# A change to a kernel

A Trainium2 kernel in raw Bass. Each change is traced through the code before it is run; then its result is given, and at the end why.

## The inputs

From the reference program:

~~~python
kernel_name = 'mk_early_fusion_d1_tok_img1024_r4_8d2848'
~~~

The reference program's inputs, by name, type and shape:

~~~text
x: float32 [16, 3, 96, 96]
txt: float32 [16, 128, 256]
L0_tok_W: float32 [768, 256]
L0_tok_b: float32 [256]
L0_tok_cls_token: float32 [1, 1, 256]
L0_attn_W_qkv: float32 [768, 256]
L0_attn_W_o: float32 [256, 256]
L0_ffn_router_w: float32 [256, 8]
L0_ffn_w1: float32 [8, 256, 1024]
L0_ffn_b1: float32 [8, 1024]
L0_ffn_w2: float32 [8, 1024, 256]
L0_ffn_b2: float32 [8, 256]
L0_ffn_gamma: float32 [8, 256]
L0_ffn_beta: float32 [8, 256]
~~~

## The kernel

This version passes the check below. Parts that the changes do not touch are left out, as marked.

~~~python
from collections import namedtuple
from contextlib import ExitStack
import numpy as np
import concourse.bass as bass
from concourse import mybir
F32 = mybir.dt.float32
F16 = mybir.dt.float16
BF16 = mybir.dt.bfloat16
I32 = mybir.dt.int32
U32 = mybir.dt.uint32
ALU = mybir.AluOpType
ACT = mybir.ActivationFunctionType
AX = mybir.AxisListType
P = 128
NB, CH, IMG, PATCH = 16, 3, 96, 16
# ... lines 16 to 21 left out
S = 1 + NPATCH + TXT
# ... lines 23 to 29 left out
N = NB * S
# ... lines 31 to 34 left out
NS = E + 1
NP = (UNITS - E) // 2
# ... lines 37 to 82 left out
def stage_attention(nc, a, wts):
    W1H, W1L, W2H, W2L = wts
    with ExitStack() as ctx:
# ... lines 86 to 131 left out
        x2T = sb("x2T", [P, KD, 2 * P], F32)
        HR = sb("HR", [P, 2, D], F32)
        st2 = sb("st2", [P, 2, 6], F32)
        mv2 = sb("mv2", [P, 2, 2], F32)
        rs2 = sb("rs2", [P, 2, 1], F32)
        nm2 = sb("nm2", [P, 2, 1], F32)
        nb2 = sb("nb2", [P, 2, 1], F32)
        XR = sb("XR", [P, 2, 2, XROW], F32)
        m8 = sb("m8", [P, 2, 8], F32)
        i8 = sb("i8", [P, 2, 8], U32)
        idf = sb("idf", [P, 2, 2], F32)
        df = sb("df", [P, 2, 1], F32)
        ed = sb("ed", [P, 2, 1], F32)
        e1 = sb("e1", [P, 2, 1], F32)
        onehot = sb("onehot", [P, 2, 2, E], F32)
        cnt = sb("cnt", [P, 2, E], BF16)
        run = sb("run", [P, E], BF16)
        bases = sb("bases", [P, E], BF16)
        prod = sb("prod", [P, 2, 2, E], F32)
        slotf = sb("slotf", [P, 2, 2], F32)
        slotu = sb("slotu", [P, 2, 2], U32)
        stg = a["stage"][:, :].rearrange("p (a f) -> p a f", a=2)
        v = setup_views(a["stage"])
        cum, took, tf, ntf, gap = v.cum, v.took, v.tf, v.ntf, v.gap
        ctot, zf, zg, ge, gp, ni, tc_, table, ends = v.ctot, v.zf, v.zg, v.ge, v.gp, v.ni, v.tc, v.table, v.ends
        pads = v.pad.rearrange("p (h c) -> p h c", h=2)
        small = PT[:, :, :, :].rearrange("p a j t -> p (a j t)")
        wq32 = small[:, 0:3 * D * KD].rearrange("p (k f) -> p k f", k=KD)
        wo32 = small[:, 3 * D * KD:4 * D * KD].rearrange("p (k f) -> p k f", k=KD)
        room = W2L[:, :, :].rearrange("p a d -> p (a d)").bitcast(F32)
        TOK = NB * NPATCH
        tok_tiles = [(t * P, min(P, TOK - t * P)) for t in range(-(-TOK // P))]
        cut = np.cumsum([0, KP * TOK, KP * D, D, len(tok_tiles) * D]).tolist()
        pt = room[:, cut[0]:cut[1]].rearrange("p (k n) -> p k n", k=KP)
        pw = room[:, cut[1]:cut[2]].rearrange("p (k d) -> p k d", k=KP)
        pb = room[:, cut[2]:cut[3]]
        emb = room[:, cut[3]:cut[4]].rearrange("p (t d) -> p t d", d=D)
        A6 = ps("A6", [P, 512])
        A7 = ps("A7", [P, 512])
        AQ = ps("AQ", [P, 2, 512])
        AS = [ps("AS0", [P, 512]), ps("AS1", [P, 512])]
        AT = [ps("AT0", [P, 512]), ps("AT1", [P, 512])]
        LG, RK = (A6[:, w:w + 2 * E].rearrange("p (a e) -> p a e", a=2) for w in (2 * E, 0))
        acc = [bank[:, 0:D] for bank in (A7, AS[0], AS[1], AT[0], AT[1])]
        EARLY = P // NPATCH
        names = ("tokw_in tokb_in emb_mm emb_ok pe_out const_in qwo_in h_in hr_in w1st w2st cleared ready wcv w1hi w2hi w1lo w2lo "
                 "ve1_ok rsp1 rs1_ok xn_ok xT_ps xh_ok xl_ok qk_ps v_ps v_ok rt_ok rope_ok hi_ok lo_ok "
                 "xs_ps rows_in qk_in s_ps s_max mt_ps mt_ok mrow st_ps exp_ok sel_ok sum_ps pv_ps rc_ok on_ok "
                 "oh_ok ol_ok pj_ps h2_ok h2_out gate_step ve2_ok rsp2 rs2_ok x2_ok x2b_ok x2t_ps x2t_ok "
                 "lg_ps df_ok ed_ok cnt_ok rk_ps slot_ok row_ok scattered norm_step route_step place_step norm_step2 c_in cleared_tab setup_step ends_ok tab pads").split()
        s = {n: sem(n) for n in names}
        patch_in = [sem(f"patch_in{k}") for k in range(KP)]
        block = ctx.enter_context(nc.Block())
        def await_(eng, name, value):
            if isinstance(value, int) and value <= 0:
                return
# ... lines 188 to 193 stand in the diff
            for b in range(NB + 4):
                one(b, b % 2)
        CONSTS = [(ident, "ident"), (ident_b, "ident_b"), (minus_h, "minus_h"), (mask_m, "mask_m"), (mask_t, "mask_t"),
                  (cosT, "cosT"), (sinT, "sinT"), (upper, "upper"), (bases, "bases"), (ones_b, "ones_b"), (route_c, "route_c")]
        @block.sync
        def _(sp):
            for k in range(KP):
                sp.dma_start(pt[:, k, :], a["patch_t"][k * P:(k + 1) * P, :]).then_inc(patch_in[k], 16)
            for t, n in CONSTS:
                dst = t[:].bitcast(mybir.dt.uint16) if t.dtype == BF16 else t[:]
                sp.dma_start(dst, a[n]).then_inc(s["const_in"], 16)
            sp.dma_start(rw[:, :, :], a["router"].rearrange("(k p) e -> p k e", p=P)).then_inc(s["const_in"], 16)
            txt = a["txt"].rearrange("b t d -> (b t) d")
            def load_text(dst, b, landed):
                sp.dma_start(dst[0:1, 0, :], a["cls"].rearrange("a b d -> (a b) d")).then_inc(landed, 16)
                sp.dma_start(dst[HEAD:P, 0, :], txt[bass.ds(b * TXT, P - HEAD), :]).then_inc(landed, 16)
                sp.dma_start(dst[0:TAIL, 1, :], txt[bass.ds(b * TXT + P - HEAD, TAIL), :]).then_inc(landed, 16)
            def load_patches(dst, b, landed):
                if dst is H and b < EARLY:
                    src = emb[b * NPATCH:(b + 1) * NPATCH, 0, :]
                else:
                    src = a["pe_rows"][bass.ds(b * NPATCH, NPATCH), :]
                sp.dma_start(dst[1:HEAD, 0, :], src).then_inc(landed, 16)
            def load_rows(dst, b, landed):
                load_patches(dst, b, landed)
                load_text(dst, b, landed)
            def store_patches(tiles):
                for t in tiles:
                    r0, n = tok_tiles[t]
                    sp.wait_ge(s["emb_ok"], t + 1)
                    sp.dma_start(a["pe_rows"][r0:r0 + n, :], emb[0:n, t, :]).then_inc(s["pe_out"], 16)
            def spread_one(dst, slot, src, q):
                for two in range(2):
                    sp.dma_start(dst[2 * slot + two:P:8, :, 0:S], src[:, two, q, :]).then_inc(s["qk_in"], 16)
            def spread_keys(b):
                keys = KA[:, b % 3]
                sp.wait_ge(s["hi_ok"], b + 1)
                await_(sp, "st_ps", 8 * (b - 2))
                spread_one(keys, 0, qkh, 1)
                spread_one(keys, 2, qkh, 1)
            def spread_keys_low(b):
                sp.wait_ge(s["lo_ok"], b + 1)
                spread_one(KA[:, b % 3], 1, qkl, 1)
            def spread_queries(b, par):
                queries = QA[:, par]
                await_(sp, "st_ps", 8 * (b - 1))
                spread_one(queries, 0, qkh, 0)
                spread_one(queries, 1, qkh, 0)
                spread_one(queries, 2, qkl, 0)
            def move_maxima(b, par):
                sp.wait_ge(s["mt_ok"], 2 * b + 2)
                rows = QA[6:71:64, par]
                sp.dma_start(rows[:, :, 0:P], mT_m[:, par, :]).then_inc(s["mrow"], 16)
                for g in range(2):
                    sp.dma_start(rows[:, 4 * g:4 * g + 4, P:S],
                                 mT_t[:, par, 64 * g:64 * g + TAIL]).then_inc(s["mrow"], 16)
            def store_h2(b):
                sp.wait_ge(s["h2_ok"], b + 1)
                rows = rows_of(b)
                sp.dma_start(a["out"][bass.ds(b * S, P), :], rows[:, 0, :]).then_inc(s["h2_out"], 16)
                sp.dma_start(a["out"][bass.ds(b * S + P, TAIL), :], rows[0:TAIL, 1, :]).then_inc(s["h2_out"], 16)
            def load_setup():
                sp.wait_ge(s["w1lo"], NB)
                sp.wait_ge(s["w2lo"], NB)
                for dst, n in ((v.tc, "tile_c"), (v.ident, "ident"), (v.b1s, "b1_t"), (v.pad, "pad")):
                    sp.dma_start(dst, a[n]).then_inc(s["c_in"], 16)
            def store_first_pad():
                sp.wait_ge(s["c_in"], 16 * 4)
                sp.dma_start(two_halves(a["slots"][E * REG:E * REG + TR, :]), pads).then_inc(s["pads"], 16)
            sp.wait_ge(s["cleared"], 1)
            load_text(H, 0, s["h_in"])
            sp.wait_ge(s["emb_ok"], 1)
            load_patches(H, 0, s["h_in"])
            for third in range(3):
                sp.dma_start(KA[6:71:64, third, :, 0:S], a["ones_row"]).then_inc(s["rows_in"], 16)
            await_(sp, "xn_ok", 1)
            load_rows(H, 1, s["h_in"])
            store_patches(range(3))
# ... lines 272 to 278 stand in the diff
                if there(b - 3) and b - 3 < NB - 1:
                    await_(sp, "x2_ok", b - 3)
                    await_(sp, "h2_out", 32 * (b - 3))
                    load_rows(HR, b - 3, s["hr_in"])
                if there(b):
                    spread_keys_low(b)
                    spread_queries(b, par)
                if there(b - 1):
                    move_maxima(b - 1, 1 - par)
                if there(b - 3):
                    store_h2(b - 3)
                if b == 0:
                    store_patches(range(3, len(tok_tiles)))
                if b == 1:
                    sp.wait_ge(s["pe_out"], 16 * len(tok_tiles))
                if there(b + 2) and there(b):
                    await_(sp, "xn_ok", b + 2)
                    load_rows(H, b + 2, s["h_in"])
            rounds(sp, one)
            sp.wait_ge(s["ends_ok"], 1)
            store_pads(nc, sp, range(E // 2), a, pads, ends, s["pads"])
            sp.wait_ge(s["h2_out"], 32 * NB)
            sp.wait_ge(s["pads"], 16 * (E + 1))
        @block.gpsimd
        def _(pool):
            nc.gpsimd.memset(H[:, 1, :], 0.0)
            nc.gpsimd.memset(HR[:, 1, :], 0.0)
            nc.gpsimd.memset(ohl[:, :, :, S:2 * P], 0.0)
            nc.gpsimd.memset(VZ[:, :, :, 0:NH:2, DK:2 * DK], 0.0)
            nc.gpsimd.memset(VZ[:, :, :, 1:NH:2, 0:DK], 0.0)
            for odd in range(2):
                nc.gpsimd.memset(onesZ[:, odd, odd * DK:(odd + 1) * DK], 1.0)
                nc.gpsimd.memset(onesZ[:, odd, (1 - odd) * DK:(2 - odd) * DK], 0.0)
            nc.gpsimd.memset(run[:, :], 0.0)
            nc.gpsimd.memset(mhalf[:, :, :], -0.5)
            nc.gpsimd.memset(minus[:, :, :], -1.0)
            nc.gpsimd.memset(PTt[:, :, :, :], 0.0)
            nc.gpsimd.memset(mT_m[:, :, :], 0.0)
            nc.gpsimd.memset(mT_t[:, :, :], 0.0)
            nc.gpsimd.memset(QA[:, :, :, :], 0.0)
            nc.gpsimd.memset(KA[:, :, :, :], 0.0).then_inc(s["cleared"], 1)
            pool.wait_ge(s["cleared"], 1)
            def rsqrt(mv, rs, nm, nb, which, b):
                pool.wait_ge(s["ve" + which + "_ok"], b + 1)
                nc.gpsimd.tensor_tensor(rs[:, :, :], rs[:, :, :], mhalf[:, :, :], ALU.pow).then_inc(s["rsp" + which], 1)
                pool.wait_ge(s["rsp" + which], b + 1)
                nc.gpsimd.tensor_tensor(nb[:, :, :], nm[:, :, :], rs[:, :, :], ALU.mult).then_inc(s["rs" + which + "_ok"], 1)
            def rope(b):
                pool.wait_ge(s["rt_ok"], 2 * b + 2)
                nc.gpsimd.tensor_tensor(rc[:, 0], rc[:, 0], rsn[:, 1], ALU.subtract)
                nc.gpsimd.tensor_tensor(rc[:, 1], rc[:, 1], rsn[:, 0], ALU.add).then_inc(s["rope_ok"], 1)
            def lows(b):
                pool.wait_ge(s["hi_ok"], b + 1)
                await_(pool, "qk_in", 192 * b)
                nc.gpsimd.tensor_tensor(qkl[:, :, :, :], rc[:, :, :, :], qkh[:, :, :, :], ALU.subtract).then_inc(s["lo_ok"], 1)
            def select(b, units):
                for u in units:
# ... lines 336 to 373 left out
            def one(b, par):
# ... lines 375 to 390 left out
                if there(b - 3) and b - 3 == NB - 1:
# ... lines 392 to 394 left out
                if there(b - 3) and b - 3 < NB - 1:
# ... lines 396 to 399 left out
            pool.wait_ge(s["scattered"], 64 * NB)
        @block.scalar
        def _(act):
# ... lines 403 to 418 left out
            def x2_apply(b):
                act.wait_ge(s["rs2_ok"], b + 1)
                await_(act, "x2b_ok", b)
                await_(act, "xT_ps", min(b + 5, NB))
# ... lines 423 to 431 left out
            def v_copy(b, par):
                act.wait_ge(s["v_ps"], b + 1)
                v = A6[:, :].rearrange("p (a h d) -> p a h d", a=2, h=NH)
                for odd in range(2):
                    nc.scalar.activation(VZ[:, par, :, odd:NH:2, odd * DK:(odd + 1) * DK], v[:, :, odd:NH:2, :],
                                         ACT.Copy, scale=1.0 / WSCALE).then_inc(s["v_ok"], 1)
            def highs(b):
                act.wait_ge(s["rope_ok"], b + 1)
                await_(act, "qk_in", 192 * b)
                nc.scalar.activation(qkh[:, :, :, :], rc[:, :, :, :], ACT.Copy).then_inc(s["hi_ok"], 1)
            def exps(b, r):
                if r == 0:
                    await_(act, "pv_ps", b)
                for odd in range(2):
                    act.wait_ge(s["st_ps"], 8 * b + 2 * r + odd + 1)
                    if r < 3:
                        a0, n = ST_UNITS[r]
                        nc.scalar.activation(PT[:, odd, a0:a0 + n, :],
                                             AT[odd][:, 0:n * S].rearrange("p (j t) -> p j t", j=n),
                                             ACT.Exp, scale=DK ** -0.5).then_inc(s["exp_ok"], 1)
                    else:
                        nc.scalar.activation(PTt[0:TAIL, odd, :, :],
                                             AT[odd][0:TAIL, 0:PAIRS * TAIL].rearrange("p (j t) -> p j t", j=PAIRS),
                                             ACT.Exp, scale=DK ** -0.5).then_inc(s["exp_ok"], 1)
            def load_w1(b):
                await_(act, "w1lo", b)
                act.dma_start(stg[:, 0, :].rearrange("p (a f) -> p a f", a=1),
                             a["w1"].rearrange("e (k p) f -> p (e k) f", p=P)[:, bass.ds(b, 1), :]).then_inc(s["w1st"], 16)
            def load_w2(b):
                await_(act, "w2lo", b)
                act.dma_start(stg[:, 1, :].rearrange("p (a f) -> p a f", a=4),
                             a["w2"].rearrange("e (k p) f -> p (e k) f", p=P)[:, bass.ds(b * 4, 4), :]).then_inc(s["w2st"], 16)
            def w_high(b, which):
                n, high, landed, done = ((1, W1H, "w1st", "w1hi"), (4, W2H, "w2st", "w2hi"))[which]
                act.wait_ge(s[landed], 16 * b + 16)
                nc.scalar.activation(high[:, bass.ds(b * n, n), :], stg[:, which, :].rearrange("p (a f) -> p a f", a=n),
                                     ACT.Copy, scale=WSCALE).then_inc(s[done], 1)
            def o_high(b):
                act.wait_ge(s["on_ok"], b + 1)
                await_(act, "pj_ps", b)
                nc.scalar.activation(oh[:, :, 0:S], oT[:, :, :], ACT.Copy).then_inc(s["oh_ok"], 1)
            def x2_turned(b):
                act.wait_ge(s["x2t_ps"], b + 1)
                nc.scalar.activation(x2T[:, :, :], A7[:, :].rearrange("p (k t) -> p k t", k=KD), ACT.Copy).then_inc(s["x2t_ok"], 1)
            def x2_copy(b):
                act.wait_ge(s["x2_ok"], b + 1)
                await_(act, "scattered", 64 * b)
                twice = xn[:, :, :].rearrange("p a (c d) -> p a c d", c=1).to_broadcast([P, 2, 2, D])
                nc.scalar.activation(XR[:, :, :, 0:D], twice, ACT.Copy).then_inc(s["x2b_ok"], 1)
            def gate_exp(b):
                act.wait_ge(s["df_ok"], b + 1)
                nc.scalar.activation(ed[:, :, :], df[:, :, :], ACT.Exp).then_inc(s["ed_ok"], 1)
            def one(b, par):
                if there(b - 4):
                    x2_apply(b - 4)
                if there(b - 3):
# ... lines 488 to 496 stand in the diff
                    x2_turned(b - 4)
                if there(b):
                    highs(b)
                if there(b - 2):
                    exps(b - 2, 1)
                    exps(b - 2, 2)
# ... lines 503 to 518 stand in the diff
            x_high(0, 0)
            x_low(0, 0)
            load_w1(0)
            load_w2(0)
            act.wait_ge(s["wcv"], 4)
            rounds(act, one)
            act.wait_ge(s["c_in"], 16 * 4)
            act.wait_ge(s["ends_ok"], 1)
            store_pads(nc, act, range(E // 2, E), a, pads, ends, s["pads"])
        @block.vector
        def _(dve):
            def embed(tiles):
                for t in tiles:
                    n = tok_tiles[t][1]
                    dve.wait_ge(s["emb_mm"], t + 1)
                    nc.vector.tensor_tensor(emb[0:n, t, :], acc[t][0:n, :], pb[0:n, :], ALU.add).then_inc(s["emb_ok"], 1)
            def low_weights():
                dve.wait_ge(s["wcv"], 2)
                nc.vector.scalar_tensor_tensor(out=wq_l[:, :, :], in0=wq32, scalar=WSCALE, in1=wq_h[:, :, :],
                                               op0=ALU.mult, op1=ALU.subtract).then_inc(s["wcv"], 1)
                nc.vector.scalar_tensor_tensor(out=wo_l[:, :, :], in0=wo32, scalar=WSCALE, in1=wo_h[:, :, :],
                                               op0=ALU.mult, op1=ALU.subtract).then_inc(s["wcv"], 1)
            dve.wait_ge(s["tokb_in"], 16)
            dve.wait_ge(s["cleared"], 1)
            embed(range(1))
            def stats(link, src, st, mv, nm, ve):
                for half in range(2):
                    ins = nc.vector.bn_stats(st[:, half, :], src[:, half, :])
                link(ins, alone=True)
                for half in range(2):
                    ins = nc.vector.bn_aggr(mv[:, half, :], st[:, half, :])
                link(ins)
                nc.vector.tensor_scalar(nm[:, :, :], mv[:, :, 0:1], -1.0, None, ALU.mult)
                return nc.vector.tensor_scalar(ve[:, :, :], mv[:, :, 1:2], LN1_EPS, None, ALU.add)
            def norm1_stats(b):
                link = Chain(dve, s["norm_step"], 2 * b, s["cleared"])
                dve.wait_ge(s["h_in"], 64 * b + 64)
                await_(dve, "xn_ok", b)
                stats(link, H, st1, mv1, nm1, rs1).then_inc(s["ve1_ok"], 1)
            def rotate(b):
                dve.wait_ge(s["qk_ps"], b + 1)
                await_(dve, "lo_ok", b)
                for dst, table in ((rc, cosT), (rsn, sinT)):
                    if dst is rsn:
                        await_(dve, "qk_in", 192 * b)
                    nc.vector.tensor_tensor(dst[:, :, :, :], AQ[:, :, 0:2 * S].rearrange("p a (q t) -> p a q t", q=2),
                                            table[:, :].rearrange("p (o q t) -> p o q t", o=1, q=1).to_broadcast([P, 2, 2, S]),
                                            ALU.mult).then_inc(s["rt_ok"], 1)
            def maxima(b, r):
                for odd in range(2):
                    dve.wait_ge(s["s_ps"], 8 * b + 2 * r + odd + 1)
                    if r < 2:
                        nc.vector.tensor_reduce(mx_m[:, odd, 4 * r:4 * r + 4],
                                                AS[odd][:, :].rearrange("p (j t) -> p j t", j=4), AX.X, ALU.max).then_inc(s["s_max"], 1)
                    else:
                        a0, n, gap = TAIL_UNITS[r - 2]
                        nc.vector.tensor_reduce(mx_t[:, odd * 4 + a0:odd * 4 + a0 + n],
                                                AS[odd][:, 0:n * S].rearrange("p (j t) -> p j t", j=n), AX.X, ALU.max).then_inc(s["s_max"], 1)
            def maxima_turned(b, par):
                dve.wait_ge(s["mt_ps"], b + 1)
                nc.vector.scalar_tensor_tensor(out=mT_m[:, par, :], in0=AS[0][0:2 * PAIRS, 0:P], scalar=-1.0 / MSCALE,
                                               in1=mT_m[:, par, :], op0=ALU.mult, op1=ALU.add).then_inc(s["mt_ok"], 1)
                nc.vector.scalar_tensor_tensor(out=mT_t[:, par, :], in0=AS[0][0:8, P:2 * P], scalar=-1.0 / MSCALE,
                                               in1=mT_t[:, par, :], op0=ALU.mult, op1=ALU.add).then_inc(s["mt_ok"], 1)
            def w_low(b, which):
                n, high, low, made, done = ((1, W1H, W1L, "w1hi", "w1lo"), (4, W2H, W2L, "w2hi", "w2lo"))[which]
                dve.wait_ge(s[made], b + 1)
                nc.vector.scalar_tensor_tensor(out=low[:, bass.ds(b * n, n), :], in0=stg[:, which, :].rearrange("p (a f) -> p a f", a=n),
                                               scalar=WSCALE, in1=high[:, bass.ds(b * n, n), :],
                                               op0=ALU.mult, op1=ALU.subtract).then_inc(s[done], 1)
            RS, NS2 = 4, 2
            both = [bank[:, 0:KD * S].rearrange("p (k t) -> p k t", k=KD) for bank in AT]
            def o_sums(b):
                dve.wait_ge(s["sum_ps"], b + 1)
                await_(dve, "oh_ok", b)
                await_(dve, "ol_ok", b)
                nc.vector.reciprocal(oT[:, :, :], both[1]).then_inc(s["rc_ok"], 1)
            def o_norm(b):
                dve.wait_ge(s["pv_ps"], b + 1)
                dve.wait_ge(s["rc_ok"], b + 1)
                nc.vector.tensor_tensor(oT[:, :, :], both[0], oT[:, :, :], ALU.mult).then_inc(s["on_ok"], 1)
            def o_low(b):
                dve.wait_ge(s["oh_ok"], b + 1)
                nc.vector.tensor_tensor(ol[:, :, 0:S], oT[:, :, :], oh[:, :, 0:S], ALU.subtract).then_inc(s["ol_ok"], 1)
            def residual(b, link):
                dve.wait_ge(s["pj_ps"], b + 1)
                rows = rows_of(b)
                if rows is HR:
                    dve.wait_ge(s["hr_in"], 64 * b + 64)
                else:
                    dve.wait_ge(s["xn_ok"], b + 1)
                nc.vector.scalar_tensor_tensor(out=rows[:, :, :], in0=A7[:, :].rearrange("p (a t) -> p a t", a=2),
                                               scalar=1.0 / WSCALE, in1=rows[:, :, :], op0=ALU.mult, op1=ALU.add).then_inc(s["h2_ok"], 1)
                dve.wait_ge(s["h2_ok"], b + 1)
                stats(link, rows, st2, mv2, nm2, rs2).then_inc(s["ve2_ok"], 1)
            def choose(b, link):
                wait_apart(dve, s["lg_ps"], b + 1, s["cleared"])
                for half in range(2):
                    ins = nc.vector.max(m8[:, half, :], LG[:, half, :])
                link(ins, alone=True)
                for half in range(2):
                    ins = nc.vector.max_index(i8[:, half, :], m8[:, half, :], LG[:, half, :])
                link(ins)
                nc.vector.tensor_tensor(df[:, :, :], m8[:, :, 1:2], m8[:, :, 0:1], ALU.subtract).then_inc(s["df_ok"], 1)
                link(nc.vector.tensor_tensor(idf[:, :, :], i8[:, :, 0:2],
                                             route_c[:, 16:18].rearrange("p (a o) -> p a o", o=1).to_broadcast([P, 2, 2]), ALU.add))
                link(nc.vector.tensor_tensor(onehot[:, :, :, :], route_c[:, 0:E].rearrange("p (a c e) -> p a c e", a=1, c=1).to_broadcast([P, 2, 2, E]),
                                             idf[:, :, :].rearrange("p a (c o) -> p a c o", o=1).to_broadcast([P, 2, 2, E]), ALU.is_equal))
                nc.vector.tensor_tensor(cnt[:, :, :], onehot[:, :, 0, :], onehot[:, :, 1, :], ALU.add).then_inc(s["cnt_ok"], 1)
            def place(b, link):
                dve.wait_ge(s["rk_ps"], b + 1)
                ranked = RK[:, :, :].rearrange("p a (c e) -> p a c e", c=1).to_broadcast([P, 2, 2, E])
                nc.vector.tensor_tensor(prod[:, :, :, :], onehot[:, :, :, :], ranked, ALU.mult)
                link(nc.vector.tensor_tensor(run[:, :], run[:, :], cnt[:, 0, :], ALU.add))
                nc.vector.tensor_reduce(slotf[:, :, :], prod[:, :, :, :], AX.X, ALU.add)
                link(nc.vector.tensor_tensor(run[:, :], run[:, :], cnt[:, 1, :], ALU.add))
                await_(dve, "scattered", 64 * b)
                nc.vector.tensor_copy(slotu[:, :, :], slotf[:, :, :]).then_inc(s["slot_ok"], 1)
            def clear_setup():
                nc.vector.memset(cum[:, :, :, 0:E], 0.0)
                nc.vector.memset(took[:, 1, E:2 * E], 0.0).then_inc(s["cleared_tab"], 1)
            norm1_stats(0)
            low_weights()
            embed(range(1, 3))
            dve.wait_ge(s["const_in"], 16 * (len(CONSTS) + 1))
            def one(b, par):
                if b == NB + 1:
                    clear_setup()
                link = Chain(dve, s["place_step"], (b - 4) * 2)
                link2 = Chain(dve, s["route_step"], (b - 4) * RS)
                link3 = Chain(dve, s["norm_step2"], (b - 3) * NS2)
                if there(b - 3):
                    o_low(b - 3)
                if there(b):
                    rotate(b)
                if there(b - 1):
                    maxima(b - 1, 0)
                    maxima(b - 1, 1)
                if there(b - 4):
                    choose(b - 4, link2)
                if there(b + 1) and there(b):
# ... lines 660 to 665 stand in the diff
                if there(b - 4):
                    place(b - 4, link)
                if there(b - 1):
# ... lines 669 to 681 stand in the diff
            dve.wait_ge(s["cleared_tab"], 1)
            dve.wait_ge(s["rk_ps"], NB)
            link(nc.vector.tensor_copy(ctot, AQ[0:1, 0, 0:E]))
            link(nc.vector.tensor_tensor(zf, ctot, tc_[:, TILES * E:TILES * E + E], ALU.add))
            nc.vector.tensor_copy(ends, zf).then_inc(s["ends_ok"], 1)
            link(nc.vector.tensor_scalar(zg, ctot, float(P - 1), None, ALU.add))
            link(nc.vector.tensor_copy(ni[:, 0, :], zg))
            for i, shift in ((1, P.bit_length() - 1), (2, P.bit_length())):
                ins = nc.vector.tensor_single_scalar(ni[:, i, :], ni[:, 0, :], shift, ALU.arith_shift_right)
            link(ins)
            link(nc.vector.tensor_copy(ntf[:, :, :], ni[:, 1:3, :]))
            def running(group, counts):
                link(nc.vector.tensor_copy(cum[:, group, 0, E:2 * E], counts))
                for i, d in enumerate((1, 2, 4)):
                    link(nc.vector.tensor_tensor(cum[:, group, i + 1, E:2 * E], cum[:, group, i, E:2 * E],
                                                 cum[:, group, i, E - d:2 * E - d], ALU.add))
                return cum[:, group, 3, :]
            pairs = running(0, ntf[:, 1, :])
            link(nc.vector.tensor_single_scalar(took[:, 0, :], pairs, float(NP), ALU.min))
            link(nc.vector.tensor_tensor(took[:, 1, 0:E], took[:, 0, E:2 * E], took[:, 0, E - 1:2 * E - 1], ALU.subtract))
            link(nc.vector.scalar_tensor_tensor(out=took[:, 2, 0:E], in0=took[:, 1, 0:E], scalar=-2.0, in1=ntf[:, 0, :],
                                                op0=ALU.mult, op1=ALU.add))
            singles = running(1, took[:, 2, 0:E])
            nc.vector.tensor_scalar(gap[:, 0, :], took[:, 1, 0:E], -float(TR), float(REG), ALU.mult, ALU.add)
            link(nc.vector.tensor_scalar(gap[:, 1, :], took[:, 2, 0:E], -float(P), float(REG), ALU.mult, ALU.add))
            link(nc.vector.tensor_tensor(zg, took[:, 1, 1:E + 1], took[:, 1, 0:E], ALU.subtract))
            link(nc.vector.scalar_tensor_tensor(out=gap[:, 1, :], in0=zg, scalar=float(TR), in1=gap[:, 1, :],
                                                op0=ALU.mult, op1=ALU.add))
            tn = tc_[:, 0:TILES * E].rearrange("o (t e) -> o t e", e=E)
            groups = ((slice(0, NP), NP, took[:, 0, E:2 * E], 0), (slice(NP, TILES), NS, singles[:, E:2 * E], 1))
            for rows, n, bound, g in groups:
                ins = nc.vector.tensor_tensor(ge[:, rows, :], tn[:, rows, :],
                                              bound.rearrange("o (a e) -> o a e", a=1).to_broadcast([1, n, E]), ALU.is_ge)
            link(ins)
            for rows, n, bound, g in groups:
                ins = nc.vector.tensor_tensor(gp[:, rows, :], ge[:, rows, :],
                                              gap[:, g, :].rearrange("o (a e) -> o a e", a=1).to_broadcast([1, n, E]), ALU.mult)
            link(ins)
            link(nc.vector.tensor_reduce(tf[:, 0, :], ge[:, :, :], AX.X, ALU.add))
            link(nc.vector.tensor_reduce(tf[:, 1, :], gp[:, :, :], AX.X, ALU.add))
            link(nc.vector.tensor_tensor(tf[:, 1, :], tf[:, 1, :], tc_[:, TILES * E + E:], ALU.add))
            link(nc.vector.scalar_tensor_tensor(out=tf[:, 1, NP:TILES], in0=took[:, 1, 0:1].to_broadcast([1, NS]), scalar=float(TR),
                                                in1=tf[:, 1, NP:TILES], op0=ALU.mult, op1=ALU.add))
            link(nc.vector.tensor_scalar(tf[:, 2, :], tf[:, 0, :], float(E) - 0.5, None, ALU.is_lt))
            for j in range(2):
                ins = nc.vector.tensor_tensor(tf[:, j, :], tf[:, j, :], tf[:, 2, :], ALU.mult)
            link(ins)
            link(nc.vector.tensor_scalar(tf[:, 2, :], tf[:, 2, :], -float(E * REG), float(E * REG), ALU.mult, ALU.add))
            link(nc.vector.tensor_tensor(tf[:, 1, :], tf[:, 1, :], tf[:, 2, :], ALU.add))
            nc.vector.tensor_copy(table, tf[:, 0:2, :].rearrange("o a t -> o (a t)")).then_inc(s["tab"], 1)
        @block.tensor
        def _(pe):
            mm = nc.tensor.matmul
            def embed(tiles):
                for t in tiles:
                    r0, n = tok_tiles[t]
                    for k in range(KP):
# ... lines 739 to 864 left out
                pe.wait_ge(s["v_ok"], 2 * b + 2)
                weighted(b, 0, lambda half, j, odd: VZ[:, par, half, 2 * j + odd, :]).then_inc(s["pv_ps"], 1)
            def project(b):
                pe.wait_ge(s["ol_ok"], b + 1)
                await_(pe, "x2t_ok", b)
                for half in range(2):
                    for k in range(KD):
                        t = slice(half * P, half * P + P)
                        ins = three(A7[:, half * D:(half + 1) * D], oh[:, k, t], ol[:, k, t], wo_h[:, k, :], wo_l[:, k, :],
                                    k == 0, k == KD - 1)
                ins.then_inc(s["pj_ps"], 1)
            def x2_turn(b):
                pe.wait_ge(s["x2_ok"], b + 1)
                turn(A7, xn, "x2t_ps")
            def logits(b):
                pe.wait_ge(s["x2t_ok"], b + 1)
                pe.wait_ge(s["v_ok"], 2 * min(b + 4, NB))
                for half in range(2):
                    for k in range(KD):
                        ins = mm(LG[:, half, :], x2T[:, k, half * P:(half + 1) * P], rw[:, k, :],
                                 start=(k == 0), stop=(k == KD - 1))
                ins.then_inc(s["lg_ps"], 1)
            def ranks(b):
                pe.wait_ge(s["cnt_ok"], b + 1)
                await_(pe, "slot_ok", b)
                if b == NB - 1:
                    for i, part in enumerate((run[:, :], cnt[:, 0, :], cnt[:, 1, :])):
                        mm(AQ[:, 0, 0:E], ones_b[:, 0:1].to_broadcast([P, P]), part, start=(i == 0), stop=(i == 2))
                for half in range(2):
                    out = RK[:, half, :]
                    mm(out, upper[:, :], cnt[:, half, :], start=True, stop=False)
                    ones = ones_b[:, 0:1].to_broadcast([P, P])
                    mm(out, ones, bases[:, :], start=False, stop=False)
                    if half:
                        mm(out, ones, cnt[:, 0, :], start=False, stop=False)
                    ins = mm(out, ones, run[:, :], start=False, stop=True)
                ins.then_inc(s["rk_ps"], 1)
            x_turn(0)
            x_lessen(0, 0)
            pe.wait_ge(s["wcv"], 4)
            def one(b, par):
                if there(b):
                    project_qk(b, par)
                if b == 0:
                    embed(range(3, len(tok_tiles)))
                    pe.wait_ge(s["rows_in"], 48)
                if there(b - 1):
                    scores(b - 1, 1 - par, 0)
                if there(b - 2):
                    scores_turned(b - 2, par, 0)
                if there(b - 1):
                    project_v(b - 1, 1 - par, b + 1 if there(b) else b)
                if there(b - 4):
                    x2_turn(b - 4)
                if there(b - 1):
                    scores(b - 1, 1 - par, 1)
                if there(b - 2):
# ... lines 922 to 935 stand in the diff
                    scores_turned(b - 2, par, 3)
                if there(b - 1):
                    maxima_turn(b - 1)
                if there(b + 1) and there(b):
                    x_turn(b + 1)
                if there(b - 2):
                    sums(b - 2)
                if there(b + 1) and there(b):
                    x_lessen(b + 1, 1 - par)
                if there(b - 2):
                    values(b - 2, par)
            rounds(pe, one)
RING = 4
FB = 2
def stage_experts(nc, a, wts):
    W1H, W1L, W2H, W2L = wts
    with ExitStack() as ctx:
        sb = lambda n, s, d: ctx.enter_context(nc.sbuf_tensor(n, s, d))
        sem = lambda n: ctx.enter_context(nc.semaphore(n))
        v = setup_views(a["stage"])
        ident, b1s, table = v.ident, v.b1s, v.table
        gam = sb("gam", [P, E, D], F32)
        bet = sb("bet", [P, E, D], F32)
        b2s = sb("b2s", [P, E, D], F32)
        X = sb("X", [P, RING, 2, XROW], F32)
        gd = sb("gd", [P, RING, 2, 2], F32)
        xh = sb("xh2", [P, 2, KD, TR], F16)
        xl = sb("xl2", [P, 2, KD, TR], F16)
        hf = sb("hf", [P, KF, TR], F32)
        hh = sb("hh", [P, 2, KF, TR], F16)
        hl = sb("hl", [P, 2, KF, TR], F16)
        xb = sb("xb", [P, 2, 2, D], F32)
        r = a["stage"][:, FF:FF + 2 * D].rearrange("p (a d) -> p a d", a=2)
        st = sb("st", [P, 2, 6], F32)
        mv = sb("mv", [P, 2, 2], F32)
        rs = sb("rs", [P, 2, 1], F32)
        rg = sb("rg", [P, 2, 1], F32)
        ve = sb("ve", [P, 2, 1], F32)
        mhalf = sb("mhalf2", [P, 2, 1], F32)
        nrm = sb("nrm", [P, 2, D], F32)
        y = sb("y", [P, 2, 2, D], F32)
        du = sb("du", [P, 2, 2, 1], U32)
        XT = [ctx.enter_context(nc.psum_tensor(f"XT{i}", [P, KD, TR], F32)) for i in range(2)]
        HP = [ctx.enter_context(nc.psum_tensor(f"HP{i}", [P, FB, TR], F32)) for i in range(KF // FB)]
        OP = [ctx.enter_context(nc.psum_tensor(f"OP{i}", [P, 2, D], F32)) for i in range(2)]
        names = ("ve_ok rs_ok half_ok params_in ready2 xt_ps xh_ok xl_ok gd_ok h_ps h_ok hh_ok hl_ok o_ps xb_ok r_ok "
                 "norm_step2 nrm_ok scaled_ok y_ok y_out").split()
        s = {n: sem(n) for n in names}
        x_in = [sem(f"x_in_{i}") for i in range(RING)]
        block = ctx.enter_context(nc.Block())
        def rounds(eng, one):
            for t in range(RING):
                one(t, t)
            fours = (NP - 1) // RING
            with eng.Fori(1, fours) as g:
                for c in range(RING):
# ... lines 992 to 994 left out
        def there(t):
            return not isinstance(t, int) or 0 <= t < TILES
# ... lines 997 to 1117 left out
        def _(dve):
# ... lines 1119 to 1133 left out
            CH = 3
# ... lines 1135 to 1231 left out
        a["stage"] = ctx.enter_context(nc.sbuf_tensor("stage", [P, 2 * FF], F32))
# ... lines 1233 to 1238 left out
def constants():
# ... lines 1240 to 1276 left out
    which = np.concatenate([np.arange(NP), np.arange(NS)])
    t[0, :TILES * E] = np.repeat(which, E)
    t[0, TILES * E:TILES * E + E] = np.arange(E) * REG
    t[0, TILES * E + E:] = which * np.repeat([TR, P], [NP, NS])
# ... lines 1281 to 1286 left out
def kernel(**inputs):
# ... lines 1288 to 1292 left out
    x = g["x"].reshape(NB, CH, GRID, PATCH, GRID, PATCH)
    arrays = {
        "patch_t": x.transpose(1, 3, 5, 0, 2, 4).reshape(CH * PATCH * PATCH, NB * NPATCH),
# ... lines 1296 to 1306 left out
    a["pe_rows"] = nc.dram_tensor("pe_rows", (NB * NPATCH, D), _mybir.dt.float32).ap()
# ... lines 1308 to 1310 left out
    return r.results[0]["out_0"][:N].reshape(NB, S, D)
~~~

## The check

Each version is built for the chip and then run in the instruction-level simulator with its race detector on. The run must end, and the outputs must be finite and agree with the reference within bounds. A version can fail by a data race, a semaphore race, a deadlock, NaN or inf, wrong values, a read of memory that it has not written, or a refusal by the build. The simulator fills memory that was never written with NaN and refuses most reads of bytes that still belong to an earlier tile. The race detector takes semaphore waits and drains, with what follows from them, as order. Queue order serves between TensorE's matmuls and transposes, except in the row-tile case below; on another engine it does not order a compute instruction's write after an earlier compute instruction's read, whatever the distance. It also counts as data races, when nothing orders them, two engines on one PSUM bank and 32-partition quadrant, reads included; two matmuls from different row tiles of one tiling mode into one bank and quadrant; and two Pool instructions in which different Q7 cores both read or both write the same 16 partitions, the cores being counted from each operand's start partition. A wait on an engine's compute instruction covers its earlier compute instructions. Most reads of SBUF or PSUM bytes last written under another tensor's name are refused, padding included.

## Change 1, to the kernel above

~~~diff
--- before.py
+++ after.py
@@ -188,6 +188,18 @@
             eng.wait_ge(s[name], value)
         def there(b):
             return not isinstance(b, int) or 0 <= b < NB
+        middle = range(3, NB)
+        pieces = [[[2 * i, 2 * i + 1] for i in range(3)] for which in range(2)]
+        for i in middle:
+            for which in range(2):
+                left = sum(len(p) for p in pieces[which])
+                pieces[which].append([left] if (i + which) % 2 else [])
+        for which in range(2):
+            left = sum(len(p) for p in pieces[which])
+            rest = list(range(left, NB))
+            pieces[which] += [rest[:2], rest[2:], [], []]
+        def weights_of(b, which, place):
+            return pieces[which][b][place:place + 1]
         def rows_of(b):
             return H if b == NB - 1 else HR
         def rounds(eng, one):
@@ -272,7 +284,7 @@
             def one(b, par):
                 if there(b):
                     spread_keys(b)
-                if b == NB:
+                if b == NB + 2:
                     load_setup()
                 if b == NB + 2:
                     store_first_pad()
@@ -488,9 +500,11 @@
                     o_high(b - 3)
                 if there(b - 2):
                     exps(b - 2, 0)
-                if there(b) and there(b - 1):
-                    load_w1(b)
-                    load_w2(b)
+                if b:
+                    for piece in weights_of(b, 0, 0):
+                        load_w1(piece)
+                    for piece in weights_of(b, 1, 0):
+                        load_w2(piece)
                 if there(b - 1):
                     v_copy(b - 1, 1 - par)
                 if there(b - 4):
@@ -503,16 +517,22 @@
                 if there(b - 4):
                     gate_exp(b - 4)
                     x2_copy(b - 4)
+                for piece in weights_of(b, 0, 1):
+                    w_high(piece - 1, 0)
+                    load_w1(piece)
+                for piece in weights_of(b, 1, 1):
+                    w_high(piece - 1, 1)
+                    load_w2(piece)
                 if there(b + 1) and there(b):
                     xn_apply(b + 1)
                 if there(b - 2):
                     exps(b - 2, 3)
-                if there(b):
-                    w_high(b, 0)
+                for piece in pieces[0][b][-1:]:
+                    w_high(piece, 0)
                 if there(b + 1) and there(b):
                     x_high(b + 1, 1 - par)
-                if there(b):
-                    w_high(b, 1)
+                for piece in pieces[1][b][-1:]:
+                    w_high(piece, 1)
                 if there(b + 1) and there(b):
                     x_low(b + 1, 1 - par)
             xn_apply(0)
@@ -660,6 +680,9 @@
                     norm1_stats(b + 1)
                 if b == 0:
                     embed(range(3, len(tok_tiles)))
+                for which in range(2):
+                    for piece in weights_of(b, which, 1):
+                        w_low(piece - 1, which)
                 if there(b - 1):
                     maxima(b - 1, 2)
                     maxima(b - 1, 3)
@@ -669,13 +692,13 @@
                     maxima_turned(b - 1, 1 - par)
                 if there(b - 3):
                     residual(b - 3, link3)
-                if there(b):
-                    w_low(b, 0)
+                for piece in pieces[0][b][-1:]:
+                    w_low(piece, 0)
                 if there(b - 2):
                     o_sums(b - 2)
                     o_norm(b - 2)
-                if there(b):
-                    w_low(b, 1)
+                for piece in pieces[1][b][-1:]:
+                    w_low(piece, 1)
             rounds(dve, one)
             link = Chain(dve, s["setup_step"], 0)
             dve.wait_ge(s["c_in"], 16 * 4)
@@ -922,14 +945,14 @@
                     scores_turned(b - 2, par, 1)
                 if there(b - 4):
                     logits(b - 4)
-                if there(b - 3):
-                    project(b - 3)
                 if there(b - 1):
                     scores(b - 1, 1 - par, 2)
                 if there(b - 2):
                     scores_turned(b - 2, par, 2)
                 if there(b - 4):
                     ranks(b - 4)
+                if there(b - 3):
+                    project(b - 3)
                 if there(b - 1):
                     scores(b - 1, 1 - par, 3)
                 if there(b - 2):
~~~

### Trace

1. The diff, hunk by hunk:
 - Hunk 1 builds `pieces[which][b]`, the weight pieces of each of the 20 rounds, and `weights_of`.
 - Hunk 2 (sync) moves `load_setup()` from round NB to NB + 2. It touches the `stage` views, `c_in`, `w1lo` and `w2lo`.
 - Hunk 3 (scalar) replaces the one load per round with the first piece of the round (`stg`, `w1st`, `w2st`).
 - Hunk 4 (scalar) adds a mid-round high and second load, and final highs by piece (`W1H`, `W2H`, `w1hi`, `w2hi`).
 - Hunk 5 (vector) adds a mid-round low after `norm1_stats`/`embed`.
 - Hunk 6 (vector) drives the final lows by piece (`W1L`, `W2L`, `w1lo`, `w2lo`).
 - Hunk 7 (tensor) moves `project(b - 3)` after `ranks(b - 4)` (bank A7, `pj_ps`).

2. The piece table, with NB = 16. Rounds 0, 1, 2 hold [0,1], [2,3], [4,5] for both weights.
 - `which` 0 takes one piece on odd i, 3 to 15: pieces 6 to 12. Then 13 are placed and `rest` = [13,14,15], so round 16 = [13,14], round 17 = [15], and 18 and 19 are empty.
 - `which` 1 takes one on even i, 4 to 14: pieces 6 to 11. `rest` = [12..15], so round 16 = [12,13] and round 17 = [14,15].
 - Each list has 3 + 13 + 4 = 20 entries, which matches `range(NB + 4)`. Every piece appears once, in order.

3. Do increments match waits? Round 0 on scalar: loads 0 were issued before the rounds and `if b:` skips them. `w_high(0, 0)` waits w1st 16, then `load_w1(1)` waits w1lo >= 1, then `w_high(0, 1)` and `load_w2(1)` follow. Vector runs `w_low(0, 0)` (w1hi >= 1), then `w_low(0, 1)` (w2hi >= 1). The final pair handles piece 1. Round 1 loads piece 2 behind w1lo >= 2. Round 4 has no w1 piece and takes w2 piece 6. Round 17 ends at w1lo = w2lo = 16. The counts agree.

4. Can the mid-round wait close a cycle? In round 0 scalar holds at `load_w1(1)` until vector passes `rotate(0)`, `norm1_stats(1)` and `embed(3..4)`.
 - `norm1_stats(1)` needs h_in 128, from loads behind xn_ok 1, which `xn_apply(0)` before the rounds should supply.
 - `embed` needs emb_mm 5, which tensor reaches after `project_qk(0)`.
 - In rounds 1 and 2, `norm1_stats(b + 1)` needs rows whose load was issued in the previous sync round, behind xn_ok of the previous scalar round.
 - In round 16, `choose(12)` needs logits, whose `x2_turned(12)` stands earlier in scalar's order.
 
 No printed line closes a cycle; the bodies of `scores` and `project_v` are left out.

5. W2L doubles as `room` at the start. From the printed views, D = 256, KD = 2, FF = 1024, KP = 6 and TOK = 576. In floats, pt is 0..3456, pw ends at 4992, pb at 5248 and emb at 6528. A W2 piece is 4 x 256 two-byte elements, or 512 floats. Does early writing hit live data? `w_low(0, 1)` now sits after `embed(range(3, len(tok_tiles)))`, whose wait for emb_mm 5 covers all tensor reads of pt and pw. Pieces 9 and 10, which hold pb and the start of emb, come in rounds 10 and 12. Pieces 11 and 12 come in rounds 14 and 16. None is earlier than before the change.

6. Reuse of `stg` between pieces: `await_(act, "w1lo", b)` for piece b needs `w_low(b-1)`, which itself waited for `w_high(b-1)`. Both readers have finished before the next DMA. The same holds for w2.

7. The other users of `stage`. `stg = a["stage"][:, :].rearrange("p (a f) -> p a f", a=2)` spans all 2*FF columns of all 128 partitions. `v = setup_views(a["stage"])` puts `cum` and `took` into the same tensor. The sync side moved to round 18 and still waits w1lo 16 and w2lo 16, so `load_setup` is safe. What of the vector side?
 - `if b == NB + 1: clear_setup()` is unchanged. It runs at the top of vector's round 17, with `nc.vector.memset(cum[:, :, :, 0:E], 0.0)` and the memset of `took`. Only later in that round do `w_low(14, 1)`, `w_low(15, 0)` and `w_low(15, 1)` run.
 - Before the change the last lows were in round 15, so `stage` was free at round 17. Now round 17 still loads w1 piece 15 and w2 pieces 14 and 15.

8. Is there any order between the memsets and those DMAs? The scalar queue issues `load_w1(15)` after w1lo >= 15 (`w_low(14, 0)`, vector round 16) and `load_w2(14)` after w2lo >= 14 (`w_low(13, 1)`, the end of round 16). Ahead of them in scalar's round 17 stand `x2_apply(13)`, `o_high(14)` (on_ok 15, given in vector round 16) and `exps(15, 0)` (st_ps). None is shown to wait on a vector instruction after the memsets. The memsets' only signal, `cleared_tab`, is awaited by vector itself after the rounds. In the other direction, no wait on w1st or w2st stands before `clear_setup()`.
 
 The layout of `setup_views` is left out, but its choice does not rescue this. The half with columns 0..1023 is written by `load_w1(15)`, the other by `load_w2(14)`, and both cover every partition. Wherever `cum` lies, a DMA write and a vector write meet unordered.

9. The values are damaged too. If a memset lands after a DMA, zeros enter the weights. If it lands before, the weights overwrite the zero margins of `cum`, which `running` reads as `cum[:, group, i, E - d:2 * E - d]`. In the w2 half, `load_w2(15)` overwrites them in any case.

10. Moving `project`: `project(b - 3)` awaits ol_ok and x2t_ok >= b - 3, which is the turn of b - 4 in the same round, so A7 has been read. `ranks` needs cnt_ok from `choose`, which comes before vector's `residual`. `residual` still waits pj_ps, and no vector step ahead of `ranks` needs `project`. This closes.

11. Weighing: the counts, the W2L scratch and the moved projection hold. The setup clear was left at round 17 while staging now runs through round 17. That collision is unordered on every schedule, and the detector should report it before the outputs are compared. The forecast is a data race on `stage`, with wrong values as the consequence behind it.

Verdict before the run: it fails with a data race (chance of passing: 4 in 100).

### Result

The version failed with a data race.

~~~text
RaceCondition: Single-core race (core 0)
WRITE(stage) without proper synchronization with prior op READ(stage) which is DVE instruction #635, but this WRITE is only synchronized with DVE instructions through #633.
Prior Instruction I-3683 : DVE TensorScalarPtr wait:S[w2hi]>=14 out=[dt.float16@W2L_set+13312:[[16384, 128], [1, 1024]]] in=[dt.float32@stage_set+1024:[[2048, 128], [1, 1024]], 64, dt.float16@W2H_set+13312:[[16384, 128], [1, 1024]]] op0=AluOpType.mult reverse0=False op1=AluOpType.subtract reverse1=False apply_transpose=False is_tensor_scalar_addr=False is_scalar_tensor_tensor=True is_tensor_tensor_scan=False negate_second_output=False  update:S[w2lo]++1
Current Instruction I-3684 : DVE Memset out=[dt.float32@stage_set+1043:[[2048, 1], [16, 8], [1, 8]]] mode=Const constant=0 
~~~

## Trying a fix

Steps 7 and 8 found the premature clear. The reported pair is an earlier one: `w2hi` >= 14 and W2L+13312 identify `w_low(13, 1)`, DVE #635, against the `cum` memset at stage+1043, covered only through #633. The clear must wait for all 16 lows.

~~~diff
--- before.py
+++ after.py
@@ -656,4 +656,6 @@
                 nc.vector.tensor_copy(slotu[:, :, :], slotf[:, :, :]).then_inc(s["slot_ok"], 1)
             def clear_setup():
+                dve.wait_ge(s["w1lo"], NB)
+                dve.wait_ge(s["w2lo"], NB)
                 nc.vector.memset(cum[:, :, :, 0:E], 0.0)
                 nc.vector.memset(took[:, 1, E:2 * E], 0.0).then_inc(s["cleared_tab"], 1)
@@ -663,5 +665,5 @@
             dve.wait_ge(s["const_in"], 16 * (len(CONSTS) + 1))
             def one(b, par):
-                if b == NB + 1:
+                if b == NB + 2:
                     clear_setup()
                 link = Chain(dve, s["place_step"], (b - 4) * 2)
~~~

At round 18 all lows have been issued, so the two waits for 16 can be met. They order the memsets after the lows' reads, and through `w1hi`, `w2hi`, `w1st` and `w2st` after the highs and the DMA writes. `load_setup` fills `tc`, `ident`, `b1s` and `pad`, and the clear writes `cum` and `took`, so their views are likely disjoint. The remaining risk is a fault in the late rounds of the moved projection, hidden until now; none is visible. Chance of passing: 87 in 100.

The patched version passed the check.

The run confirms the cause and the later clear in the simulator; the patched version was not run on a chip. This cures the fault and keeps the change: only the clear moves a round, giving up its place beside the last staging. The `w1lo` wait adds no order, since the `w2lo` wait covers `w_low(15, 0)`. Just after `rounds(dve, one)` would also serve. The forecast's disjoint views rest on the left-out `setup_views`.

## Why change 1 failed

The deciding rule is the check's: off TensorE, queue order does not order a compute instruction's write after an earlier compute instruction's read. In the original kernel the last `w_low` stood in round 15, and round 16's waits on `h2_ok` and `rc_ok` covered it.

The reported pair alone would likely survive on a chip, where the Trainium skill's PSUM page describes VectorE's queue as strict FIFO. The placement would not, by step 9's overwrite.

The trace in hindsight. Step 7 decided it: the clear stayed at round 17 while staging moved into that round. The piece table of step 2 holds on recount.

The trace did not raise the pair that the message names, the memset against vector's own preceding read in `w_low(13, 1)`. Step 8 looked only at the DMAs of round 17, whose collision is real by the printed waits but was not reported. The patched version has neither it nor step 9's overwrite. The message settles the layout left open in step 8: `cum` lies in the w2 half. Step 4 rested partly on left-out bodies; the patched version keeps the same piece schedule, and its pass settles that step for the simulator.

To carry over. When work on a shared buffer is moved to later rounds, recheck every other user fixed at a round number. That includes a compute instruction's write that follows the last compute read on the same engine, at whatever distance, which off TensorE this check orders only by a wait or a drain.
